# A change to a kernel

A Trainium2 kernel in raw Bass. Each change is traced through the code before it is run; then its result is given, and at the end why.

## The inputs

From the reference program:

~~~python
kernel_name = 'mk_recurrent_d2_jaxref_r8_923da4'
~~~

The reference program's inputs, by name, type and shape:

~~~text
L0_attn_x: float32 [16, 256, 128]
L0_attn_conv_w: float32 [128, 1, 4]
L0_attn_conv_b: float32 [128]
L0_attn_W_r: float32 [128, 128]
L0_attn_b_r: float32 [128]
L0_attn_W_i: float32 [128, 128]
L0_attn_b_i: float32 [128]
L0_attn_log_a: float32 [128]
L0_attn_W_out: float32 [128, 128]
L0_attn_gamma: float32 [128]
L0_ffn_ln1_g: float32 [128]
L0_ffn_ln1_b: float32 [128]
L0_ffn_w_qkv: float32 [128, 384]
L0_ffn_b_qkv: float32 [384]
L0_ffn_w_o: float32 [128, 128]
L0_ffn_b_o: float32 [128]
L0_ffn_ln2_g: float32 [128]
L0_ffn_ln2_b: float32 [128]
L0_ffn_gate_w: float32 [128, 8]
L0_ffn_gate_b: float32 [8]
L0_ffn_W1: float32 [8, 128, 512]
L0_ffn_b1: float32 [8, 512]
L0_ffn_W2: float32 [8, 512, 128]
L0_ffn_b2: float32 [8, 128]
L1_attn_qkv_w: float32 [384, 128]
L1_attn_q_norm_w: float32 [8]
L1_attn_q_norm_b: float32 [8]
L1_attn_k_norm_w: float32 [8]
L1_attn_k_norm_b: float32 [8]
L1_attn_proj_w: float32 [128, 128]
L1_attn_proj_b: float32 [128]
L1_ffn_w_gate: float32 [352, 128]
L1_ffn_w_up: float32 [352, 128]
L1_ffn_w_down: float32 [128, 352]
~~~

## The kernel

This version passes the check below. Parts that the changes do not touch are left out, as marked.

~~~python
from contextlib import ExitStack
import numpy as np
import concourse.bass as bass
from concourse import mybir
F32 = mybir.dt.float32
BF16 = mybir.dt.bfloat16
I32 = mybir.dt.int32
ALU = mybir.AluOpType
ACT = mybir.ActivationFunctionType
AX = mybir.AxisListType
P = 128
D = 128
H = 16
# ... lines 14 to 17 left out
GROUP = NT * TILE
SEQS = GROUP // L
E = 8
# ... lines 21 to 27 left out
HG = H // JT
SLOTS = 6
MAX_ROW = 96
VW = DK + 1
EPS = 1e-5
RMS_EPS = 1e-6
SCALE = float(DK) ** -0.5
SLOT_OF = (0, 3, 5)
STORES = 6
K_CHUNKS = ((0, 128), (128, 128), (256, 96))
VECS = ["conv_w0", "conv_w1", "conv_w2", "conv_w3", "conv_b", "b_r", "b_i", "log_a", "ln1_g", "ln1_b",
        "b_q", "b_k", "ln2_g", "ln2_b", "qn_w", "qn_b", "kn_w", "kn_b"]
VEC = {n: i for i, n in enumerate(VECS)}
NVEC = len(VECS)
MATS = ["W_r", "W_i", "W_out", "wq", "wk", "wv", "wo", "q1", "k1", "v1", "proj"]
MAT = {n: i for i, n in enumerate(MATS)}
ROWS_BC = ["b_v", "b_o", "gamma", "proj_b"]
ROWI = {n: i for i, n in enumerate(ROWS_BC)}
class Steps:
    def __init__(self, eng, sem, start=0):
        self.eng, self.sem, self.base, self.n = eng, sem, start, 0
    def turn(self, base):
        self.base, self.n = base, 0
    def mark(self, ins):
        self.n += 1
        ins.then_inc(self.sem, 1)
    def sync(self):
        self.eng.wait_ge(self.sem, self.base + self.n)
    def link(self, ins):
        self.mark(ins)
        self.sync()
def tiles(g, n=NT):
    return bass.ds(g * NT, n)
def bc_last(t, n, w):
    return t[:, 0:n].unsqueeze(2).broadcast_to([P, n, w])
class Shared:
    def __init__(self, nc):
        self.nc = nc
        self.count = 0
    def name(self, name):
        self.count += 1
        return f"{name}_{self.count}"
    def sem(self, name):
        return self.nc.alloc_semaphore(self.name(name))
    def sb(self, ctx, name, shape, dt=F32):
        return ctx.enter_context(self.nc.sbuf_tensor(self.name(name), shape, dt))
    def ps(self, ctx, name, shape, dt=F32):
        return ctx.enter_context(self.nc.psum_tensor(self.name(name), shape, dt))
    def v(self, name):
        i = VEC[name]
        return self.vec[:, i:i + 1]
    def m(self, name):
        return self.mat[:, MAT[name], :]
    def rowbc(self, name, n):
        return self.row[:, ROWI[name], :].unsqueeze(1).broadcast_to([P, n, D])
def build(nc, x, vecs, b1v, mats, w1, w2, b2, gate_w, rows, gate_b, w4, consts, out):
    with ExitStack() as top:
        S = Shared(nc)
        T = x.shape[0]
        S.NG, S.NSEQ, S.NTILE, S.out = T // GROUP, T // L, T // TILE, out
        S.q_scr = [nc.dram_tensor(f"q_scratch{l}", [SLOTS, DK, H, T], BF16).ap() for l in range(2)]
        S.k_scr = [nc.dram_tensor(f"k_scratch{l}", [SLOTS, DK, H, T], BF16).ap() for l in range(2)]
        S.x_all = S.sb(top, "x_all", [P, S.NTILE, D])
        S.y_all = S.sb(top, "y_all", [P, S.NTILE, D])
        S.s_all = S.sb(top, "s_all", [P, S.NTILE, D])
        S.v_all = S.sb(top, "v_all", [P, S.NTILE, H, VW])
        S.ks = [S.sb(top, f"ks{u}", [P, H, L], BF16) for u in range(2)]
        S.qs = [S.sb(top, f"qs{u}", [P, H, L], BF16) for u in range(2)]
        S.vec = S.sb(top, "vec", [P, NVEC])
        S.b1c = S.sb(top, "b1c", [P, E * FC])
        S.mat = S.sb(top, "mat", [P, len(MATS), D])
        S.gw_sb = S.sb(top, "gw_sb", [P, E])
        S.b2_sb = S.sb(top, "b2_sb", [E, D])
        S.w1_sb, S.w2_sb = S.sb(top, "w1", [P, E, DFF]), S.sb(top, "w2", [P, E, FC, D])
        S.row = S.sb(top, "row", [P, len(ROWS_BC), D])
        S.gb_row = S.sb(top, "gb_row", [P, E])
        cst = S.sb(top, "cst", [P, 2, P])
        S.ident, S.center = (cst[:, i, :] for i in range(2))
        S.ident_b = S.sb(top, "ident_b", [P, P], BF16)
        S.tri = S.sb(top, "tri", [P, E * E])
        S.m_half = S.sb(top, "m_half", [P, 8])
        S.eps_c = S.sb(top, "eps_c", [P, 1])
        S.quarter = S.sb(top, "quarter", [P, 1])
        S.hb_r = S.sb(top, "hb_r", [P, 1])
        S.hb_i = S.sb(top, "hb_i", [P, 1])
        S.c4 = S.sb(top, "c4", [P, 1])
        S.wgu_t = S.sb(top, "wgu_t", [P, 2, I2])
        S.wd_t = S.sb(top, "wd_t", [P, 3, D])
        S.stats_ready = S.sem("stats_ready")
        S.x_in, S.w_in, S.w4_in, S.moe_in = (S.sem(n) for n in ("x_in", "w_in", "w4_in", "moe_in"))
        with nc.cleanup_on_exit():
            phase_setup(S, x, vecs, b1v, mats, w1, w2, b2, gate_w, rows, gate_b, w4, cst, consts)
        with nc.cleanup_on_exit():
            phase_pre0(S)
        with nc.cleanup_on_exit():
            phase_attention(S, 0)
        with nc.cleanup_on_exit():
            phase_moe(S)
        with nc.cleanup_on_exit():
            phase_pre1(S)
        with nc.cleanup_on_exit():
            phase_attention(S, 1)
        with nc.cleanup_on_exit():
            phase_ffn1(S)
def fp4_round(dve, st, src, nblk, w, m, amax, rs, q):
    b3 = lambda t: t.rearrange("p (b k) -> p b k", k=BLK)
    st.link(dve.tensor_reduce(amax[:, 0:nblk], b3(src), AX.X, ALU.max, apply_absolute_value=True))
    st.link(dve.tensor_scalar(amax[:, 0:nblk], amax[:, 0:nblk], 1.0 / 6.0, 1e-12, ALU.mult, ALU.max))
    st.link(dve.reciprocal(rs[:, 0:nblk], amax[:, 0:nblk]))
    st.link(dve.tensor_scalar(rs[:, 0:nblk], rs[:, 0:nblk], 1.0 - 2.0 ** -24, None, ALU.mult))
    st.link(dve.tensor_tensor(b3(w), b3(src), bc_last(rs, nblk, BLK), ALU.mult))
    st.link(dve.tensor_scalar(m.bitcast(I32), w.bitcast(I32), 0x7F800000, 0x00400000, ALU.bitwise_and, ALU.bitwise_or))
    st.link(dve.tensor_scalar(m, m, 1.5, 2.0 ** 22, ALU.max, ALU.mult))
    st.link(dve.tensor_tensor(w, w, m, ALU.add))
    st.link(dve.tensor_tensor(w, w, m, ALU.subtract))
    st.link(dve.tensor_tensor(b3(q), b3(w), bc_last(amax, nblk, BLK), ALU.mult))
FP4_STEPS = 10
def phase_setup(S, x, vecs, b1v, mats, w1, w2, b2, gate_w, rows, gate_b, w4, cst, consts):
    nc = S.nc
    NW = 6 * P + I2
    NWB = NW // BLK
    N_LOADS = 9
    with ExitStack() as ctx:
        w4_sb = S.sb(ctx, "w4_sb", [P, NW])
        w4n = S.sb(ctx, "w4n", [P, NW])
        w4m = S.sb(ctx, "w4m", [P, NW])
        w4q = S.sb(ctx, "w4q", [P, NW])
        amax = S.sb(ctx, "amax", [P, NWB])
        rsc = S.sb(ctx, "rsc", [P, NWB])
        lna = S.sb(ctx, "lna", [P, 4])
        tp = [S.ps(ctx, f"tp{i}", [P, 512]) for i in range(4)]
        centred = S.sem("centred")
        steps_dve, steps_act = S.sem("setup_dve"), S.sem("setup_act")
        exp_ready, base_ready = S.sem("exp_ready"), S.sem("base_ready")
        w4_ready, w4_turned = S.sem("w4_ready"), S.sem("w4_turned")
        pool_done, moved, operands_set = S.sem("pool_done"), S.sem("moved"), S.sem("operands_set")
        block = ctx.enter_context(nc.Block())
        @block.sync
        def _(sp):
            sp.dma_start(S.vec[:], vecs).then_inc(S.w_in, 16)
            sp.dma_start(w4_sb[:], w4).then_inc(S.w4_in, 16)
            sp.dma_start(cst[:], consts[0:P, :].rearrange("p (i n) -> p i n", n=P)).then_inc(S.w_in, 16)
            sp.dma_start(S.x_all[:], x.rearrange("(t p) c -> p t c", p=P)).then_inc(S.x_in, 16)
            sp.dma_start(S.w1_sb[:], w1).then_inc(S.moe_in, 16)
            sp.dma_start(S.w2_sb[:], w2).then_inc(S.moe_in, 16)
            sp.wait_ge(S.w_in, 16 * N_LOADS)
            sp.wait_ge(S.x_in, 16)
        @block.scalar
        def _(act):
            def bcast(ap, n):
                return ap.rearrange("(o n) -> o n", o=1).broadcast_to([P, n])
            act.dma_start(S.mat[:], mats).then_inc(S.w_in, 16)
            act.dma_start(S.tri[:], consts[P:P + 1, 0:E * E].broadcast_to([P, E * E])).then_inc(S.w_in, 16)
            act.dma_start(S.row[:], bcast(rows, len(ROWS_BC) * D)).then_inc(S.w_in, 16)
            act.dma_start(S.gb_row[:], bcast(gate_b, E)).then_inc(S.w_in, 16)
            act.dma_start(S.b1c[:], b1v).then_inc(S.w_in, 16)
            act.dma_start(S.gw_sb[:], gate_w).then_inc(S.w_in, 16)
            act.dma_start(S.b2_sb[:], b2).then_inc(S.w_in, 16)
            act.wait_ge(S.w_in, 16 * N_LOADS)
            act.activation(lna[:, 0:1], S.v("log_a"), ACT.Exp, scale=-1.0).then_inc(exp_ready, 1)
            act.wait_ge(base_ready, 1)
            st = Steps(act, steps_act)
            st.link(act.activation(lna[:, 3:4], lna[:, 2:3], ACT.Ln))
            st.mark(act.mul(S.c4[:], lna[:, 3:4], 4.0))
            st.mark(act.mul(S.hb_r[:], S.v("b_r"), 0.5))
            st.mark(act.mul(S.hb_i[:], S.v("b_i"), 0.5))
            st.mark(act.copy(S.ident_b[:], S.ident))
            act.wait_ge(centred, 1)
            act.copy(S.mat[:, MAT["q1"]:MAT["k1"] + 1, :].rearrange("p i c -> p (i c)"), tp[3][:, 0:2 * D]
                     ).then_inc(moved, 1)
            act.wait_ge(w4_turned, 1)
            for i in range(2):
                act.copy(S.wgu_t[:, i, :], tp[i][:, 0:I2]).then_inc(moved, 1)
            for i, (_, n) in enumerate(K_CHUNKS):
                act.copy(S.wd_t[0:n, i, :], tp[2][0:n, i * P:(i + 1) * P]).then_inc(moved, 1)
        @block.gpsimd
        def _(pool):
            pool.memset(S.m_half[:], -0.5).then_inc(pool_done, 1)
            pool.memset(S.eps_c[:], EPS).then_inc(pool_done, 1)
            pool.memset(S.quarter[:], 0.25).then_inc(pool_done, 1)
            pool.memset(S.v_all[:], 1.0).then_inc(pool_done, 1)
        @block.vector
        def _(dve):
            st = Steps(dve, steps_dve)
            for u in range(2):
                dve.memset(S.ks[u][0:MAX_ROW], 0.0).then_inc(operands_set, 1)
                dve.memset(S.ks[u][MAX_ROW:P], 1.0).then_inc(operands_set, 1)
                dve.memset(S.qs[u][:], 0.0).then_inc(operands_set, 1)
            dve.wait_ge(exp_ready, 1)
            st.link(dve.tensor_scalar(lna[:, 1:2], lna[:, 0:1], 1.0, None, ALU.add))
            dve.reciprocal(lna[:, 2:3], lna[:, 1:2]).then_inc(base_ready, 1)
            dve.wait_ge(S.w4_in, 16)
            fp4_round(dve, st, w4_sb[:], NWB, w4n[:], w4m[:], amax, rsc, w4q[:])
            dve.sem_inc(w4_ready, 1)
        @block.tensor
        def _(pe):
            pe.wait_ge(S.w_in, 16 * N_LOADS)
            pe.wait_ge(w4_ready, 1)
            for i in range(2):
                for j, (lo, n) in enumerate(K_CHUNKS):
                    col = (3 * i + j) * P
                    pe.transpose(tp[i][:, lo:lo + n], w4q[0:n, col:col + P], S.ident[0:n, 0:n])
            for j, (lo, n) in enumerate(K_CHUNKS):
                last = pe.transpose(tp[2][0:n, j * P:(j + 1) * P], w4q[:, 6 * P + lo:6 * P + lo + n], S.ident)
            last.then_inc(w4_turned, 1)
            for i, name in enumerate(("q1", "k1")):
                last = pe.matmul(tp[3][:, i * D:(i + 1) * D], S.m(name), S.center, start=True, stop=True)
            last.then_inc(centred, 1)
def norm_stats(dve, st, src, stats, mv, ve, eps, stats_ready):
    for n in range(NT):
        st.mark(dve.bn_stats(stats[:, n, :], src(n)))
    st.sync()
    dve.sem_inc(stats_ready, 1)
    for n in range(NT):
        st.mark(dve.bn_aggr(mv[:, n, :], stats[:, n, :]))
    st.sync()
    return dve.tensor_scalar(ve[:, 0:NT], mv[:, :, 1], eps, None, ALU.add)
def pipeline(eng, ng, turn):
    turn(-1, 1, True, False, False)
    turn(0, 0, True, True, False)
    if ng > 2:
        with eng.Fori(0, (ng - 2) // 2) as pair:
            turn(pair * 2 + 1, 1, True, True, True)
            turn(pair * 2 + 2, 0, True, True, True)
    turn(ng - 1, 1, False, True, True)
    turn(ng, 0, False, False, True)
def store_all_parts(sp, S, layer, parts, parts_ready, stored):
    def store(g, u):
        cols = bass.ds(g * GROUP, GROUP)
        sp.wait_ge(parts_ready, g + 1)
        for part in range(3):
            n, at = 3 - part, SLOT_OF[part]
            sp.dma_start(S.k_scr[layer][at:at + n, :, :, cols].rearrange("s d h t -> (d h) s t"),
                         parts[u][:, 1, part, :].unsqueeze(1).broadcast_to([P, n, GROUP])).then_inc(stored[u], 16)
            sp.dma_start(S.q_scr[layer][at:at + n, :, :, cols].rearrange("s d h t -> (d h) s t"),
                         parts[u][:, 0, 0:n, :]).then_inc(stored[u], 16)
    with sp.Fori(0, S.NG // 2) as pair:
        for u in range(2):
            store(pair * 2 + u, u)
    for u in range(2):
        sp.wait_ge(stored[u], 16 + 16 * STORES * (S.NG // 2))
def parts_free(eng, stored, g, u):
    eng.wait_ge(stored[u], (g - u) * (16 * STORES // 2) + 16)
def phase_pre0(S):
    nc = S.nc
    NG = S.NG
    with ExitStack() as ctx:
        sb = lambda n, shape, dt=F32: S.sb(ctx, n, shape, dt)
        sem = S.sem
        stats, mv = sb("stats", [P, NT, 6]), sb("mv", [P, NT, 2])
        ve, vr, ms = sb("ve", [P, NT]), sb("vr", [P, NT]), sb("ms", [P, NT])
        rstd_x, rstd_h, rms = sb("rstd_x", [P, NT]), sb("rstd_h", [P, NT]), sb("rms", [P, NT])
        xn, hn = sb("xn", [P, NT, D]), sb("hn", [P, NT, D])
        xn_t, h1_t = sb("xn_t", [P, GROUP]), sb("h1_t", [P, GROUP])
        xc = sb("xc", [P, SEQS, L])
        tr, ti, a, a2, sc, gi, hs = (sb(n, [P, GROUP]) for n in ("tr", "ti", "a", "a2", "sc", "gi", "hs"))
        ssq, squares = sb("ssq", [P, NT]), sb("squares", [P, NT, D])
        parts = [sb(f"parts{u}", [P, 2, 3, GROUP], BF16) for u in range(2)]
        rest = sb("rest", [P, 2, GROUP])
        p_xn, p_hn, p_r, p_i, p_q, p_k, p_v, p_s = (S.ps(ctx, n, [P, 512]) for n in
                                                    ("p_xn", "p_hn", "p_r", "p_i", "p_q", "p_k", "p_v", "p_s"))
        steps_ahead, steps_now, steps_behind = sem("steps_ahead"), sem("steps_now"), sem("steps_behind")
        steps_pool, steps_act = sem("steps_pool"), sem("steps_act")
# ... lines 291 to 301 left out
        def _(sp):
            for u in range(2):
                sp.sem_inc(stored[u], 16)
            store_all_parts(sp, S, 0, parts, parts_ready, stored)
        @block.gpsimd
        def _(pool):
            st = Steps(pool, steps_pool)
            def turn(t, u, ahead, now, behind):
                if ahead:
# ... lines 311 to 315 left out
                    st.link(pool.tensor_tensor(vr[:], rstd_x[:], rstd_x[:], ALU.mult))
                    st.link(pool.tensor_tensor(vr[:], vr[:], mv[:, :, 1], ALU.mult))
                    st.link(pool.tensor_tensor(vr[:], vr[:], S.eps_c[:].broadcast_to([P, NT]), ALU.add))
# ... lines 319 to 329 left out
        def _(dve):
# ... lines 331 to 336 left out
            def norms(g):
# ... lines 338 to 340 left out
                for n in range(NT):
                    sa.mark(dve.tensor_scalar(xn[:, n, :], S.x_all[:, bass.ds(g * NT + n, 1), :], mv[:, n, 0:1],
                                              rstd_x[:, n:n + 1], ALU.subtract, ALU.mult))
# ... lines 344 to 347 left out
                for n in range(NT):
                    sa.mark(dve.tensor_scalar(hn[:, n, :], xn[:, n, :], rstd_h[:, n:n + 1], None, ALU.mult))
# ... lines 350 to 352 left out
            def convolve(g):
# ... lines 354 to 356 left out
                sn.link(dve.tensor_scalar(xc[:], x3, S.v("conv_w3"), S.v("conv_b"), ALU.mult, ALU.add))
                for back in (1, 2, 3):
                    sn.link(dve.scalar_tensor_tensor(xc[:, :, back:], x3[:, :, :L - back], S.v(f"conv_w{3 - back}"),
                                                     xc[:, :, back:], ALU.mult, ALU.add))
                dve.sem_inc(conv_ready, 1)
            def left_over(g, u):
                dve.wait_ge(part1_ready, g + 1)
                for i, (ps, bias) in enumerate(((p_q, "b_q"), (p_k, "b_k"))):
                    sn.mark(dve.scalar_tensor_tensor(rest[:, i, :], ps[:], S.v(bias), parts[u][:, i, 0, :],
# ... lines 366 to 375 left out
            def third_part(g, u):
                dve.wait_ge(part2_ready, g + 1)
                sn.link(dve.tensor_tensor(parts[u][:, :, 2, :], rest[:], parts[u][:, :, 1, :], ALU.subtract))
                dve.sem_inc(parts_ready, 1)
            def gate(g):
# ... lines 381 to 383 left out
                sn.link(dve.scalar_tensor_tensor(gi[:], ti[:], 1.0, xc[:].rearrange("p s t -> p (s t)"),
                                                 ALU.add, ALU.mult))
                dve.sem_inc(gated, 1)
                assert sn.n == PER_NOW, sn.n
            def scan(g):
                sbh.turn(g * PER_BEHIND)
                dve.wait_ge(sc_ready, g + 1)
                sbh.link(dve.tensor_tensor(gi[:], gi[:], sc[:], ALU.mult))
                dve.wait_ge(s_done, g + 1)
                for s in range(SEQS):
                    cols = slice(s * L, (s + 1) * L)
                    sbh.mark(dve.tensor_tensor_scan(hs[:, cols], a[:, cols], gi[:, cols], 0.0, ALU.mult, ALU.add))
                sbh.sync()
                dve.sem_inc(hs_ready, 1)
            def mean_squares(g):
                dve.wait_ge(ss_ready, g + 1)
                dve.tensor_scalar(ms[:], ssq[:], 1.0 / D, RMS_EPS, ALU.mult, ALU.add).then_inc(ms_ready, 1)
            def keep_s(g):
                dve.wait_ge(rms_ready, g + 1)
                for n in range(NT):
                    sbh.mark(dve.scalar_tensor_tensor(S.s_all[:, bass.ds(g * NT + n, 1), :],
                                                      p_s[:, n * D:(n + 1) * D], rms[:, n:n + 1],
                                                      S.row[:, ROWI["gamma"], :], ALU.mult, ALU.mult))
# ... lines 407 to 433 left out
        def _(act):
            st, sq = Steps(act, steps_act), Steps(act, sem("steps_squares"))
            def first_part(g, u):
# ... lines 437 to 439 left out
                st.mark(act.activation(parts[u][:, 0, 0, :], p_q[:], ACT.Identity, bias=S.v("b_q")))
                st.mark(act.activation(parts[u][:, 1, 0, :], p_k[:], ACT.Identity, bias=S.v("b_k")))
# ... lines 442 to 455 left out
            def second_part(g, u):
                act.wait_ge(rest_ready, g + 2)
                act.copy(parts[u][:, :, 1, :], rest[:]).then_inc(part2_ready, 1)
# ... lines 459 to 486 left out
                    scale(t)
            for free in (xnt_ready, ht_ready, tanh_ready):
                act.sem_inc(free, 1)
            pipeline(act, NG, turn)
        @block.tensor
        def _(pe):
            def gates(g):
                pe.wait_ge(conv_ready, g + 2)
                pe.wait_ge(tanh_ready, g + 1)
                xcf = xc[:].rearrange("p s t -> p (s t)")
                pe.matmul(p_r[:], S.m("W_r"), xcf, start=True, stop=True)
                pe.matmul(p_i[:], S.m("W_i"), xcf, start=True, stop=True).then_inc(gates_done, 1)
            def project_s(g):
                pe.wait_ge(hs_ready, g + 2)
                pe.wait_ge(s_kept, g + 1)
                for n in range(NT):
                    last = pe.matmul(p_s[:, n * D:(n + 1) * D], hs[:, n * P:(n + 1) * P], S.m("W_out"),
                                     start=True, stop=True)
                last.then_inc(s_done, 1)
            def qkv(g):
                pe.wait_ge(xn_ready, g + 1)
                pe.wait_ge(xnt_ready, g + 1)
                for n in range(NT):
                    last = pe.transpose(p_xn[:, n * P:(n + 1) * P], xn[:, n, :], S.ident)
                last.then_inc(xn_turned, 1)
                pe.wait_ge(hn_ready, g + 1)
                pe.wait_ge(ht_ready, g + 1)
                for n in range(NT):
                    last = pe.transpose(p_hn[:, n * P:(n + 1) * P], hn[:, n, :], S.ident)
                last.then_inc(hn_turned, 1)
                pe.wait_ge(ht_ready, g + 2)
                pe.wait_ge(rest_ready, g + 1)
                pe.wait_ge(v_kept, g + 1)
                pe.matmul(p_q[:], S.m("wq"), h1_t[:], start=True, stop=True)
                pe.matmul(p_k[:], S.m("wk"), h1_t[:], start=True, stop=True)
                for n in range(NT):
                    last = pe.matmul(p_v[:, n * D:(n + 1) * D], h1_t[:, n * P:(n + 1) * P], S.m("wv"),
                                     start=True, stop=True)
                last.then_inc(qkv_done, 1)
            def turn(t, u, ahead, now, behind):
                if now:
                    gates(t)
                if behind:
                    project_s(t - 1)
                if ahead:
                    qkv(t + 1)
            for free in (xn_turned, hn_turned, s_done):
                pe.sem_inc(free, 1)
            pipeline(pe, NG, turn)
def phase_attention(S, layer):
    nc = S.nc
    NB = S.NSEQ
    HALF = H // 2
    with ExitStack() as ctx:
        sb = lambda n, shape, dt=F32: S.sb(ctx, n, shape, dt)
        sem = S.sem
        ks, qs = S.ks, S.qs
        vs = [sb(f"vs{u}", [P, 2, H, VW]) for u in range(2)]
        N_BANK, N_PR = 4, 4
        pr = [sb(f"pr{i}", [P, JT, L]) for i in range(N_PR)]
        neg_max = sb("neg_max", [P, 2, 2, HALF])
        max_rest = sb("max_rest", [P, 2, HALF])
        max_parts = [sb(f"max_parts{i}", [P, 2, 3, HALF], BF16) for i in range(2)]
        max_rows = [sb(f"max_rows{i}", [3 * HALF, L], BF16) for i in range(2)]
        o_raw = sb("o_raw", [P, HG, L])
        o_rec, o_n, o_t = sb("o_rec", [P, 2, H]), sb("o_n", [P, 2, H, DK]), sb("o_t", [P, L])
        bank = [S.ps(ctx, f"bank{i}", [P, 512]) for i in range(N_BANK)]
        score = [S.ps(ctx, f"score{i}", [P, 2, L]) for i in range(2)]
        p_o = S.ps(ctx, "p_o", [P, HG, L])
        operands_in = [[sem(f"operands_in{u}{half}") for half in range(2)] for u in range(2)]
        rows_in = [sem("rows_in0"), sem("rows_in1")]
        o_set, v_copied = sem("o_set"), sem("v_copied")
        bank_full, bank_free, pr_free = sem("bank_full"), sem("bank_free"), sem("pr_free")
        score_full, exp_done = sem("score_full"), sem("exp_done")
        steps_split, steps_norm = sem("steps_split"), sem("steps_norm")
        parts_ready, rows_ready = sem("max_parts"), sem("max_rows")
        turn_started = sem("turn_started")
        o_moved, o_turned, o_ready, ot_ready = sem("o_moved"), sem("o_turned"), sem("o_ready"), sem("ot_ready")
        STEPS = 2 * HG
        block = ctx.enter_context(nc.Block())
# ... lines 567 to 574 stand in the diff
            return what[0] == "max" and what[1] < CARRIED or what == ("rows", 0)
        def sequence_of(what, b):
            return b + 1 if of_next(what) else b - 1 if what[0] == "norm" else b
        def plan(s, maxima, norm):
            head = (2 * (s - LATE)) % H
            rows, rest = AT.get(s, ([], []))
            uses = [("max", head)] + rows + [("max", head + 1)] + rest
            return [x for x in uses if (maxima or not of_next(x)) and (norm or x[0] != "norm")]
        FIRST = [x for s in range(LATE, STEPS) for x in plan(s, True, False) if of_next(x)]
        SEQ0 = [x for s in range(STEPS) for x in plan(s, True, False)]
        SEQ = [x for s in range(STEPS) for x in plan(s, True, True)]
        assert 2 * len(SEQ) % N_BANK == 0
        BASE0 = len(FIRST)
        BASE1 = BASE0 + len(SEQ0)
        def base(b, kind):
            return 0 if kind == "first" else BASE0 if kind == "start" else BASE1 + (b - 1) * len(SEQ)
        def bank_of(kind, u, i):
            before = {"first": 0, "start": BASE0, "middle": BASE1 + (1 - u) * len(SEQ), "last": BASE1}[kind]
            return bank[(before + i) % N_BANK]
        def sequences(eng, seq):
            seq(0, 0, "start")
            if NB > 2:
                with eng.Fori(0, (NB - 2) // 2) as pair:
                    seq(pair * 2 + 1, 1, "middle")
                    seq(pair * 2 + 2, 0, "middle")
            seq(NB - 1, 1, "last")
        def steps(kind):
            i = 0
            for s in range(STEPS):
                uses = plan(s, kind != "last", kind != "start")
                yield s, i, uses
                i += len(uses)
        LAST = [x for s in range(STEPS) for x in plan(s, False, True)]
        @block.sync
        def _(sp):
            def load(b, u, half):
                cols, heads = bass.ds(b * L, L), slice(half * HALF, (half + 1) * HALF)
                for scr, dst in ((S.k_scr[layer], ks[u]), (S.q_scr[layer], qs[u])):
                    sp.dma_start(dst[0:SLOTS * DK, heads, :],
                                 scr[:, :, heads, cols].rearrange("s d h t -> (s d) h t")
                                 ).then_inc(operands_in[u][half], 16)
            def maxima_to_queries(c, u, half):
                sp.wait_ge(rows_ready, c * 2 + half + 1)
                sp.dma_start(qs[u][MAX_ROW:MAX_ROW + 3, half * HALF:(half + 1) * HALF, :], max_rows[half][:]
                             ).then_inc(rows_in[half], 16)
            for u in range(2):
                for half in range(2):
                    load(u, u, half)
            maxima_to_queries(0, 0, 0)
            if NB > 2:
                with sp.Fori(0, (NB - 2) // 2) as pair:
                    for u in range(2):
                        b = pair * 2 + u
                        maxima_to_queries(b, u, 1)
                        sp.wait_ge(score_full, b * HALVES + HALVES // 2)
                        load(b + 2, u, 0)
                        maxima_to_queries(b + 1, 1 - u, 0)
                        sp.wait_ge(score_full, (b + 1) * HALVES)
                        load(b + 2, u, 1)
            maxima_to_queries(NB - 2, 0, 1)
            maxima_to_queries(NB - 1, 1, 0)
            maxima_to_queries(NB - 1, 1, 1)
            for half in range(2):
                sp.wait_ge(rows_in[half], 16 * NB)
        @block.gpsimd
        def _(pool):
            def copy_v(b, u):
                pool.tensor_copy(vs[u][:], S.v_all[:, bass.ds(2 * b, 2), :, :]).then_inc(v_copied, 1)
            st = Steps(pool, steps_split)
            def split(c, half, before):
# ... lines 645 to 653 stand in the diff
                uses = {"first": FIRST, "start": SEQ0, "middle": SEQ}[kind]
                return base(b, kind) + uses.index(("max", head)) + 1
            copy_v(0, 0)
            copy_v(1, 1)
            split(0, 0, after(0, "first", HALF - 1))
            split(0, 1, after(0, "start", H - 1))
            split(1, 0, after(0, "start", HALF - 1))
            if NB > 2:
                with pool.Fori(0, (NB - 2) // 2) as pair:
                    for u in range(2):
                        b = pair * 2 + u + 1
                        split(b, 1, after(b, "middle", H - 1))
                        pool.wait_ge(pr_free, b * STEPS + N_PR)
                        copy_v(b + 1, u)
                        split(b + 1, 0, after(b, "middle", HALF - 1))
            split(NB - 1, 1, base(NB - 1, "last") + LAST.index(("max", H - 1)) + 1)
        @block.vector
        def _(dve):
            sn = Steps(dve, steps_norm)
            def consume(c, use, bk, what):
                kind, i = what
                if kind == "max":
                    dve.wait_ge(bank_full, use + 1)
                    dve.tensor_reduce(neg_max[:, i // HALF, :, i % HALF:i % HALF + 1],
                                      bk[:].rearrange("p (q t) -> p q t", t=L), AX.X, ALU.max, negate=True
                                      ).then_inc(bank_free, 1)
                elif kind == "rows":
                    dve.wait_ge(bank_full, use + 1)
                    if isinstance(c, int) and c == 0:
                        pass
                    else:
                        dve.wait_ge(rows_in[i], 16 * c)
                    dve.tensor_copy(max_rows[i][:], bk[0:3 * HALF, 0:L // 2].bitcast(BF16)).then_inc(bank_free, 1)
                    dve.wait_ge(bank_free, use + 1 + N_BANK)
                    dve.sem_inc(rows_ready, 1)
                else:
                    norm(c, use, bk, i)
            def norm(c, use, bk, stage):
                dve.wait_ge(bank_full, use + 1)
                if stage < 2:
                    sn.turn((c * 2 + stage) * 1)
                    heads = bk[:].rearrange("p (h r) -> p h r", r=32)
                    sn.link(dve.reciprocal(o_rec[:, stage, :].unsqueeze(2), heads[:, :, DK:VW]))
                    dve.tensor_tensor(o_n[:, stage], heads[:, :, 0:DK],
                                      o_rec[:, stage, :].unsqueeze(2).broadcast_to([P, H, DK]), ALU.mult
                                      ).then_inc(bank_free, 1)
                    if stage == 1:
                        dve.wait_ge(bank_free, use + 1 + N_BANK)
                        dve.sem_inc(o_ready, 1)
                elif stage == 2:
                    dve.tensor_copy(o_t[:], bk[:, 0:L]).then_inc(bank_free, 1)
                    dve.wait_ge(bank_free, use + 1 + N_BANK)
                    dve.sem_inc(ot_ready, 1)
                else:
                    proj = bk[:, 0:2 * D].rearrange("p (n c) -> p n c", c=D)
                    two = bass.ds(2 * c, 2)
                    if layer == 0:
                        dve.tensor_tensor(S.y_all[:, two, :], S.y_all[:, two, :], proj, ALU.add
                                          ).then_inc(bank_free, 1)
                    else:
                        dve.tensor_tensor(S.s_all[:, two, :], proj, S.rowbc("proj_b", 2), ALU.add
                                          ).then_inc(bank_free, 1)
            def seq(b, u, kind):
                for s, first, uses in steps(kind):
                    for i, what in enumerate(uses, first):
                        consume(sequence_of(what, b), base(b, kind) + i, bank_of(kind, u, i), what)
            dve.memset(p_o[:], 0.0).then_inc(o_set, 1)
            dve.sem_inc(bank_free, N_BANK)
            for i, what in enumerate(FIRST):
                consume(0, i, bank_of("first", 0, i), what)
            sequences(dve, seq)
            for stage in range(4):
                i = len(LAST) + stage
                consume(NB - 1, base(NB - 1, "last") + i, bank_of("last", 1, i), ("norm", stage))
        @block.scalar
        def _(act):
            def move_output(b, half):
                act.wait_ge(pr_free, b * STEPS + (half + 1) * (STEPS // 2) + N_PR)
                act.wait_ge(o_turned, b + 1)
                two = slice(2 * half, 2 * half + 2)
# ... lines 734 to 750 left out
        def _(pe):
            def produce(c, u, use, bk, what):
                kind, i = what
                pe.wait_ge(bank_free, use + 1)
                if kind == "max":
                    if i % HALF == 0:
                        pe.wait_ge(operands_in[u][i // HALF], (c - u) * 16 + 32)
# ... lines 758 to 760 left out
                elif kind == "rows":
                    pe.wait_ge(parts_ready, c * 2 + i + 1)
                    pe.sem_inc(turn_started, 1)
                    turned = bk[0:3 * HALF, 0:L // 2].bitcast(BF16)
# ... lines 765 to 826 left out
            for stage in range(4):
                i = len(LAST) + stage
                produce(NB - 1, 1, base(NB - 1, "last") + i, bank_of("last", 1, i), ("norm", stage))
def phase_moe(S):
    nc = S.nc
    NG = S.NG
    with ExitStack() as ctx:
        sb = lambda n, shape, dt=F32: S.sb(ctx, n, shape, dt)
# ... lines 835 to 839 left out
        lg, top, ex = sb("lg", [P, NT, E]), sb("top", [P, NT]), sb("ex", [P, NT, E])
# ... lines 841 to 875 left out
        def _(dve):
            st, sg = Steps(dve, steps_dve), Steps(dve, steps_gate)
            PER_NORM, PER_ROUTE = 12, 17
            def norm(g, u):
# ... lines 880 to 884 left out
                for n in range(NT):
                    st.mark(dve.tensor_scalar(hn[:, n, :], S.y_all[:, bass.ds(g * NT + n, 1), :], mv[:, n, 0:1],
                                              rstd[:, n:n + 1], ALU.subtract, ALU.mult))
# ... lines 888 to 890 left out
            def route(g, u):
                dve.wait_ge(logits_done, g + 1)
                st.link(dve.tensor_tensor(lg[:], p_m[:, 0:NT * E].rearrange("p (n e) -> p n e", e=E),
                                          S.gb_row[:].unsqueeze(1).broadcast_to([P, NT, E]), ALU.add))
                st.link(dve.tensor_reduce(top[:], lg[:], AX.X, ALU.max))
                st.link(dve.tensor_tensor(ex[:], lg[:], bc_last(top, NT, E), ALU.subtract))
                dve.sem_inc(shifted, 1)
                for n in range(NT):
                    other = lg[:, n, :].unsqueeze(1).broadcast_to([P, E, E])
                    own = lg[:, n, :].unsqueeze(2).broadcast_to([P, E, E])
# ... lines 901 to 904 left out
                st.link(dve.tensor_tensor(eq[:], eq[:], S.tri[:].unsqueeze(1).broadcast_to([P, NT, E * E]), ALU.mult))
# ... lines 906 to 908 left out
                st.link(dve.scalar_tensor_tensor(ex[:], rank[:], 2.0, ex[:], ALU.is_lt, ALU.mult))
                st.link(dve.tensor_reduce(den[:], ex[:], AX.X, ALU.add))
                st.link(dve.reciprocal(den[:], den[:]))
                dve.tensor_tensor(ew[u][:], ex[:], bc_last(den, NT, E), ALU.mult).then_inc(ew_ready, 1)
# ... lines 913 to 917 left out
            def group(g, u, more):
                for e in range(E):
                    if more and e == 0:
                        norm(g + 1, 1 - u)
# ... lines 922 to 931 left out
                    for n in range(NT):
                        dve.scalar_tensor_tensor(acc[u][:, n, :], p_y[e % 2][:, n, :], ew[u][:, n, e:e + 1],
                                                 acc[u][:, n, :], ALU.mult, ALU.add).then_inc(y_free, 1)
# ... lines 935 to 938 left out
                sg.link(dve.scalar_tensor_tensor(zg[:], th[:], 1.0, acc[u][:], ALU.add, ALU.mult))
                sg.link(dve.scalar_tensor_tensor(zg[:], zg[:], 0.5, S.s_all[:, tiles(g), :], ALU.mult, ALU.mult))
                sg.mark(dve.tensor_tensor(S.x_all[:, tiles(g), :], S.x_all[:, tiles(g), :], zg[:], ALU.add))
            dve.sem_inc(y_free, 2 * NT)
            norm(0, 0)
# ... lines 944 to 947 left out
        def _(act):
            def norm(g, u):
# ... lines 950 to 959 left out
            def group(g, u, more):
                for k in range(CHUNKS):
                    if more and k == 8:
                        norm(g + 1, 1 - u)
# ... lines 964 to 975 left out
            norm(0, 0)
# ... lines 977 to 980 left out
        def _(pe):
            def norm(g, u):
# ... lines 983 to 1013 left out
            def group(g, u, more):
                for k in range(CHUNKS):
                    e, f = divmod(k, FC)
                    if more:
                        for at, stage in ((6, norm), (10, logits), (24, turn_weights), (28, bias2)):
# ... lines 1019 to 1028 left out
            norm(0, 0)
# ... lines 1030 to 1033 left out
def phase_pre1(S):
    nc = S.nc
    NG = S.NG
    with ExitStack() as ctx:
        sb = lambda n, shape, dt=F32: S.sb(ctx, n, shape, dt)
# ... lines 1039 to 1046 left out
        parts = [sb(f"parts{u}", [P, 2, 3, GROUP], BF16) for u in range(2)]
# ... lines 1048 to 1062 left out
        def _(sp):
            for u in range(2):
                sp.sem_inc(stored[u], 16)
            store_all_parts(sp, S, 1, parts, parts_ready, stored)
# ... lines 1067 to 1075 left out
        def _(dve):
# ... lines 1077 to 1082 left out
            def norm(g):
# ... lines 1084 to 1086 left out
                for n in range(NT):
                    sa.mark(dve.tensor_scalar(xn[:, n, :], S.x_all[:, bass.ds(g * NT + n, 1), :], mv[:, n, 0:1],
                                              rstd[:, n:n + 1], ALU.subtract, ALU.mult))
# ... lines 1090 to 1098 left out
            def head_norms(g):
                dve.wait_ge(head_std_ready, g + 1)
                sn.link(dve.reciprocal(head_std[:], head_std[:]))
                for i in range(2):
                    by_head = lambda t: t.rearrange("p n (d h) -> p n d h", h=H)
                    sn.mark(dve.tensor_tensor(
                        by_head(nrm[:, :, i, :]), by_head(p_qkv[:, :, i * D:(i + 1) * D]),
                        head_std[:, :, i, :].unsqueeze(2).broadcast_to([P, NT, DK, H]), ALU.mult))
# ... lines 1107 to 1109 left out
            def centre_k(g):
# ... lines 1111 to 1114 left out
                sbh.link(dve.tensor_scalar(k_mean[:], k_sum[:], 1.0 / L, None, ALU.mult))
# ... lines 1116 to 1120 left out
            def left_over(g, u):
                dve.wait_ge(part1_ready, g + 1)
                sbh.link(dve.tensor_tensor(rest[:], nrm_t[:], parts[u][:, :, 0, :], ALU.subtract))
                dve.sem_inc(rest_ready, 1)
            def third_part(g, u):
                dve.wait_ge(part2_ready, g + 1)
                sbh.link(dve.tensor_tensor(parts[u][:, :, 2, :], rest[:], parts[u][:, :, 1, :], ALU.subtract))
                dve.sem_inc(parts_ready, 1)
                assert sbh.n == PER_BEHIND, sbh.n
            def turn(t, u, ahead, now, behind):
# ... lines 1131 to 1138 left out
                if ahead:
                    norm(t + 1)
# ... lines 1141 to 1146 left out
        def _(act):
            st = Steps(act, steps_act)
            def turn(t, u, ahead, now, behind):
                if behind:
                    act.wait_ge(centred, t)
                    parts_free(act, stored, t - 1, 1 - u)
                    act.copy(parts[1 - u][:, :, 0, :], nrm_t[:]).then_inc(part1_ready, 1)
# ... lines 1154 to 1159 left out
                if behind:
                    act.wait_ge(rest_ready, t)
                    act.copy(parts[1 - u][:, :, 1, :], rest[:]).then_inc(part2_ready, 1)
# ... lines 1163 to 1205 left out
def phase_ffn1(S):
    nc = S.nc
    NG = S.NG
    with ExitStack() as ctx:
        sb = lambda n, shape, dt=F32: S.sb(ctx, n, shape, dt)
# ... lines 1211 to 1242 left out
        def _(dve):
# ... lines 1244 to 1249 left out
            def gates(g, which):
                for n in which:
                    dve.wait_ge(th_ready, g * NT + n + 1)
                    cols = slice(n * I2, (n + 1) * I2)
                    sh.link(dve.scalar_tensor_tensor(hm[:, cols], th[:, cols], 1.0, p_gu[n % 2][0][:, 0:I2],
                                                     ALU.add, ALU.mult))
                    sh.link(dve.scalar_tensor_tensor(hv[:, cols], hm[:, cols], 0.5, p_gu[n % 2][1][:, 0:I2],
                                                     ALU.mult, ALU.mult))
                    dve.sem_inc(gu_free, 1)
            def output(g):
                so.turn(g * 3)
                dve.wait_ge(tz_ready, g + 1)
                so.link(dve.scalar_tensor_tensor(z[:], tz[:], 1.0, p_z[:], ALU.add, ALU.mult))
                dve.sem_inc(z_kept, 1)
                z3 = z[:].rearrange("p (n c) -> p n c", c=D)
                so.link(dve.scalar_tensor_tensor(z3, z3, 0.5, S.s_all[:, tiles(g), :], ALU.mult, ALU.mult))
# ... lines 1266 to 1351 left out
def layout(inputs):
# ... lines 1353 to 1375 left out
    rows = np.concatenate([a[F0 + "b_qkv"][2 * D:], a[F0 + "b_o"], a[L0 + "gamma"], a[L1 + "proj_b"]])
# ... lines 1377 to 1380 left out
    consts[P, 0:E * E] = np.tril(np.ones((E, E), np.float32), -1).reshape(-1)
    got = dict(x=x, vecs=vecs, b1=b1, mats=mats, w1=w1, w2=w2, b2=a[F0 + "b2"], gate_w=a[F0 + "gate_w"], rows=rows, gate_b=a[F0 + "gate_b"],
# ... lines 1383 to 1394 left out
~~~

## The check

Each version is built for the chip and then run in the instruction-level simulator with its race detector on. The run must end, and the outputs must be finite and agree with the reference within bounds. A version can fail by a data race, a semaphore race, a deadlock, NaN or inf, wrong values, a read of memory that it has not written, or a refusal by the build. The simulator fills memory that was never written with NaN and refuses most reads of bytes that still belong to an earlier tile.

## Change 1, to the kernel above

~~~diff
--- before.py
+++ after.py
@@ -567,8 +567,8 @@
         HALVES = 2 * STEPS
         MOVE0, MOVE1 = 5, 0
         LAG = 1
-        AT = {1: ([("rows", 1)], [("norm", 0)]), 2: ([], [("norm", 1)]), 3: ([], [("norm", 2)]),
-              4: ([], [("norm", 3)]), 5: ([("rows", 0)], [])}
+        AT = {1: ([], [("norm", 0)]), 2: ([("rows", 1)], [("norm", 1)]), 3: ([], [("norm", 2)]),
+              4: ([], [("norm", 3)]), 5: ([], [("rows", 0)])}
         LATE = 1
         CARRIED = H - 2 * LATE
         def of_next(what):
@@ -645,9 +645,9 @@
                 parts, maxima = max_parts[half], neg_max[:, half]
                 st.turn((c * 2 + half) * 4)
                 pool.wait_ge(bank_free, before + N_BANK)
-                st.link(pool.tensor_copy(parts[:, :, 0, :], maxima))
+                st.link(pool.tensor_tensor(parts[:, :, 0, :], maxima, maxima, ALU.max))
                 st.link(pool.tensor_tensor(max_rest[:], maxima, parts[:, :, 0, :], ALU.subtract))
-                st.link(pool.tensor_copy(parts[:, :, 1, :], max_rest[:]))
+                st.link(pool.tensor_tensor(parts[:, :, 1, :], max_rest[:], max_rest[:], ALU.max))
                 st.link(pool.tensor_tensor(parts[:, :, 2, :], max_rest[:], parts[:, :, 1, :], ALU.subtract))
                 pool.sem_inc(parts_ready, 1)
             def after(b, kind, head):
~~~

### Trace

1. Hunk 1 edits `AT` in `phase_attention`: `("rows", 1)` goes from step 1 (between the two maxima) to step 2, and `("rows", 0)` at step 5 goes from between the maxima to after both. Touched: use order on the four `bank` tensors, `bank_full`, `bank_free`, `rows_ready`, `rows_in`, `max_rows`. Hunk 2 turns two gpsimd copies in `split` into `tensor_tensor(..., x, x, ALU.max)`. Touched: `max_parts`, `neg_max`, `max_rest`, `steps_split`.

2. Numbers. `"(d h)"` fills P=128 with H=16, so DK=8. A bank viewed as `(q t)` with q=2 gives L=256. `head = (2*(s-LATE)) % H` covering 16 heads gives STEPS=8, HG=4. PSUM: 4 banks, 2 for score, 2 for `p_o`, unchanged.

3. New plan for a middle sequence: s0: max14, max15; s1: max0, max1, norm0; s2: max2, rows1, max3, norm1; s3: max4, max5, norm2; s4: max6, max7, norm3; s5: max8, max9, rows0; s6: 10, 11; s7: 12, 13. len(SEQ)=22, and 44 % 4 = 0, so the assert holds. FIRST has 14+1=15, SEQ0 18, BASE1=33: same as before. LAST is max14, max15, norm0, rows1, norm1, norm2, norm3: 7, so the tail starts at the same use.

4. Do bank numbers agree? DVE reads `base(b, kind) + i` and `bank_of(kind, u, i)` from these lists. With 22 uses, u=1 starts at 33%4=1 and u=0 at 55%4=3; the following u=1 starts at 77%4=1. They match. PE's sequence loop is left out; its tail and FIRST naming use the same helpers.

5. Does pool wait for the right maxima? `after` computes the index by name: max15 is index 1 in SEQ, threshold base+2+4; max7 is index 13 before and after (s0 2, s1 3, s2 4, s3 3, then max6 at 12). In FIRST max7 is use 7, threshold 8+4=12. Every bank is consumed on DVE, whose queue the Trainium skill's PSUM page calls strict FIFO, so that value means the reductions finished.

6. Could `neg_max` be overwritten while pool reads it? Half 1 is read by `split(b, 1)` after max15; its next writer is max8 at s5. PE's rows1 waits `parts_ready >= 2b+2`, and DVE's rows1 at s2 waits that bank's `bank_full`, three steps ahead of max8. Half 0 is read after max7 at s4; rows0 at s5 closes it before max0 of the following sequence. The moved uses remain inside both windows.

7. Could `max_parts` be rewritten under a transpose? `split(b+1, 1)` waits for max15 of b+1, a use later than rows1 of b. `split(b+2, 0)` waits for max7 in b+1, later than rows0. Ordered through `bank_free`.

8. `max_rows` against its DMA: rows1 of c waits `rows_in[1] >= 16*c`, the full increments of 0..c-1; rows0 likewise. With c=0 there is no earlier DMA. `rows_ready` goes 1 (rows0 of 0), 2 (rows1 of 0), 3 (rows0 of 1), matching sync's `c * 2 + half + 1`.

9. Can the delay deadlock? Sync issues rows1(b), then waits `score_full >= 16b+8`, the scores of steps 0 to 3 (heads 0..7). Those need only rows0, delivered from s5 of the previous sequence. Scores for heads 8..15 begin at step 4; rows1 is consumed at s2. Rows1 depends on pool and max15. Norm0 now precedes it in LAST; norm0 needs the previous output, whose `move_output` waits `pr_free` of the previous sequence, not rows1. PE's exact wait for `rows_in` is left out, so interleaving inside a step cannot be confirmed.

10. Norm1 now follows rows1 in s2. `o_turned` is waited by `move_output`; half 0 of b has MOVE0=5, past s2. Stage 2 at s3 still follows norm1. No circle appears.

11. Pool operands: `maxima` is fp32 [P,2,8], output bf16 [P,2,8], all in SBUF. max(x,x)=x, rounded on write as the copy was, so the remainder has the same value. Two reads of one tensor already occur in `pool.tensor_tensor(vr[:], rstd_x[:], rstd_x[:], ALU.mult)`, and max is an ordinary elementwise operation. Four `st.link` calls still match `turn((c*2+half)*4)`, and each read of a result follows its wait.

12. The riskiest access is DVE's max8 write to `neg_max` half 1 after the later rows1; the `bank_full` wait for rows1, behind PE's `parts_ready` wait, closes it. Remaining doubt sits in PE's unprinted step loop. The forecast is a clean run.

Verdict before the run: it passes the check (chance of passing: 88 in 100).

### Result

The version was refused by the build.

~~~text
AssertionError: tensor_tensor on nc.gpsimd: max with in0 dt.float32, in1 dt.float32 and out dt.bfloat16 has no Pool-engine datapath: with a floating-point out the Pool engine runs only pow, or add, subtract and mult on floating-point inputs (neuron-cc: NCC_IBIR766 "the Pool engine only supports pow/add/subtract/mult for float TensorTensor", or NCC_IXCG966 / NCC_IXCG083 when in0 is a 32- or 64-bit integer); use nc.vector.tensor_tensor
  line 123, in build: phase_attention(S, 0)
  line 639, in phase_attention: @block.gpsimd
  line 658, in _: split(0, 0, after(0, "first", HALF - 1))
  line 648, in split: st.link(pool.tensor_tensor(parts[:, :, 0, :], maxima, maxima, ALU.max))
~~~

## Why change 1 failed

Another version passed the same check. Against the failing version:

~~~diff
--- before.py
+++ after.py
@@ -108,6 +108,7 @@
         S.m_half = S.sb(top, "m_half", [P, 8])
         S.eps_c = S.sb(top, "eps_c", [P, 1])
         S.quarter = S.sb(top, "quarter", [P, 1])
+        S.one = S.sb(top, "one", [P, 1])
         S.hb_r = S.sb(top, "hb_r", [P, 1])
         S.hb_i = S.sb(top, "hb_i", [P, 1])
         S.c4 = S.sb(top, "c4", [P, 1])
@@ -205,6 +206,7 @@
             pool.memset(S.m_half[:], -0.5).then_inc(pool_done, 1)
             pool.memset(S.eps_c[:], EPS).then_inc(pool_done, 1)
             pool.memset(S.quarter[:], 0.25).then_inc(pool_done, 1)
+            pool.memset(S.one[:], 1.0).then_inc(pool_done, 1)
             pool.memset(S.v_all[:], 1.0).then_inc(pool_done, 1)
         @block.vector
         def _(dve):
@@ -645,9 +647,10 @@
                 parts, maxima = max_parts[half], neg_max[:, half]
                 st.turn((c * 2 + half) * 4)
                 pool.wait_ge(bank_free, before + N_BANK)
-                st.link(pool.tensor_tensor(parts[:, :, 0, :], maxima, maxima, ALU.max))
+                ones = S.one[:].unsqueeze(2).broadcast_to([P, 2, HALF])
+                st.link(pool.tensor_tensor(parts[:, :, 0, :], maxima, ones, ALU.mult))
                 st.link(pool.tensor_tensor(max_rest[:], maxima, parts[:, :, 0, :], ALU.subtract))
-                st.link(pool.tensor_tensor(parts[:, :, 1, :], max_rest[:], max_rest[:], ALU.max))
+                st.link(pool.tensor_tensor(parts[:, :, 1, :], max_rest[:], ones, ALU.mult))
                 st.link(pool.tensor_tensor(parts[:, :, 2, :], max_rest[:], parts[:, :, 1, :], ALU.subtract))
                 pool.sem_inc(parts_ready, 1)
             def after(b, kind, head):
~~~

The rule comes from the message: on `nc.gpsimd`, a `tensor_tensor` with a floating-point output runs only pow, or add, subtract and mult on floating-point inputs. `max` has no Pool-engine datapath there.

In `split`, `st.link(pool.tensor_tensor(parts[:, :, 0, :], maxima, maxima, ALU.max))` has `in0` and `in1` in float32 and `out` in bfloat16, so the builder's assertion stops it. The reported call is the first `split(0, 0, ...)`, reached from `phase_attention(S, 0)`. The line `st.link(pool.tensor_tensor(parts[:, :, 1, :], max_rest[:], max_rest[:], ALU.max))` breaks the same rule; the build stopped before reaching it.

The repair cures both by replacing `ALU.max` with `ALU.mult` by `ones`, a supported operation. Multiplying by 1.0 leaves the value to be rounded to bf16 on the write. `S.one` exists for this and is filled by `pool.memset(S.one[:], 1.0)` in `phase_setup`, before any attention phase. The `AT` reordering is kept by the passing version and plays no part in the refusal.

On a chip. The build refuses this version, so no program exists and nothing reaches a chip.

The trace in hindsight. Step 11 went wrong. It took "max is an ordinary elementwise operation" as proof of legality and supported it with `pool.tensor_tensor(vr[:], rstd_x[:], rstd_x[:], ALU.mult)`, which shows mult on Pool and nothing about max. Whether Pool accepts the operation with these dtypes was never checked.

The printed code gave a hint, not a proof: the Pool `tensor_tensor` calls printed in full use only mult, add and subtract, while the `ALU.max` calls printed are on `dve`. The engine table of the Trainium skill's GPSIMD page sets elementwise add/mul/max against GPSIMD on speed, and the limit comes from the compiler's own checks. Step 12 then named an `AT` hazard as the riskiest access, and its conclusion of a clean run fell with step 11. The reordering counts in steps 3 to 5 recount correctly, and the passing version keeps that order.

To carry over. When a change gives a GpSimd `tensor_tensor` a new ALU operation, check that operation with the input and output dtypes against what Pool accepts: by this message, a floating-point output allows pow, or add, subtract and mult on floating-point inputs, and `max` is refused.
